# A change to a kernel

A Trainium2 kernel in raw Bass. Each change is traced through the code before it is run; then its result is given, and at the end why.

## The inputs

From the reference program:

~~~python
kernel_name = 'mk_vit_tower_d2_tok_img768_r4_172b73'
~~~

The reference program's inputs, by name, type and shape:

~~~text
x: float32 [128, 3, 64, 64]
L0_tok_ln_gamma: float32 [3840]
L0_tok_ln_beta: float32 [3840]
L0_tok_W: float32 [192, 3840]
L0_tok_b: float32 [192]
L0_attn_w_qkv: float32 [576, 192]
L0_attn_b_qkv: float32 [576]
L0_attn_w_proj: float32 [192, 192]
L0_attn_b_proj: float32 [192]
L0_ffn_gate_w: float32 [192, 4]
L0_ffn_gate_b: float32 [4]
L0_ffn_gate_center: float32 [4]
L0_ffn_w1: float32 [4, 192, 768]
L0_ffn_b1: float32 [4, 768]
L0_ffn_w2: float32 [4, 768, 192]
L0_ffn_b2: float32 [4, 192]
L1_attn_w_key: float32 [512, 192]
L1_attn_w_value: float32 [512, 192]
L1_attn_w_query: float32 [512, 192]
L1_attn_w_gate: float32 [8, 192]
L1_attn_w_out: float32 [192, 512]
L1_ffn_w_fc: float32 [192, 6144]
L1_ffn_w_proj: float32 [6144, 192]
L1_ffn_w_gate: float32 [192, 8]
~~~

## The kernel

This version passes the check below. Parts that the changes do not touch are left out, as marked.

~~~python
from contextlib import ExitStack
import concourse.bass as bass
from concourse import mybir
F32 = mybir.dt.float32
BF16 = mybir.dt.bfloat16
I32 = mybir.dt.int32
I16 = mybir.dt.int16
U32 = mybir.dt.uint32
ALU = mybir.AluOpType
ACT = mybir.ActivationFunctionType
AX = mybir.AxisListType
IMGS, CH, SIDE = 128, 3, 64
PATCH = 16
GRID = SIDE // PATCH
NTOK = GRID * GRID
TOKS = IMGS * NTOK
DIM = 192
# ... lines 18 to 22 left out
HEADS, HD = 12, 16
# ... lines 24 to 28 left out
E0, E1 = 4, 8
HID = 768
HCH = HID // 128
UPW = HID + HID // 2
TILES0 = (TOKS + E0 * 127) // 128
TILES1 = (2 * TOKS + E1 * 127) // 128
NH1, DK1 = 8, 64
C_ID, C_TRI, C_ONE = 0, 128, 256
# ... lines 37 to 43 left out
C_END = C_SEG + E0 * 16 + E1 * 32
# ... lines 45 to 59 left out
def build(nc, x_strips, x_blocks, tok_w, tok_w_un, tok_gb, tok_b, consts, qkv_w, qkv_b, proj_w, proj_b,
          gate0_w, gate0_b, ffn0_a, ffn0_b, ffn0_2, ffn0_b2, lin_q, lin_kT, lin_vT, lin_oT, lin_gT,
          gate1_w, ffn1_a, ffn1_b, ffn1_2, rows0, rows1, made0, made1, out):
    with ExitStack() as ctx:
# ... lines 64 to 66 left out
        def sem(name):
            if name not in sems:
                sems[name] = ctx.enter_context(nc.semaphore(name))
            return sems[name]
        cst = sb("cst", [128, C_END])
        h = sb("h", [128, NTOK, DIM])
        xn = sb("xn", [128, NTOK, DIM])
# ... lines 74 to 77 left out
        def view(off, shape, dt=F32, parts=slice(0, 128)):
            words = 1
            for n in shape:
                words *= n
            if dt in (BF16, I16):
                words //= 2
            v = arena[parts, off:off + words]
            if dt != F32:
                v = v.bitcast(dt)
            if len(shape) == 2:
                v = v.rearrange("p (a b) -> p a b", a=shape[0])
            if len(shape) == 3:
                v = v.rearrange("p (a b c) -> p a b c", a=shape[0], b=shape[1])
            if len(shape) == 4:
                v = v.rearrange("p (a b c d) -> p a b c d", a=shape[0], b=shape[1], c=shape[2])
            return v
        ident = cst[:, C_ID:C_ID + 128]
# ... lines 95 to 133 left out
        F1 = dict(n=1, E=E1, sel=2, tiles=TILES1, rows=K1, w1a=ffn1_a, w1b=ffn1_b, w2=view(0, [E1 * HCH * DIM]),
                  seg=C_SEG + E0 * 16, src=rows1, made=made1)
        F0 = dict(n=0, E=E0, sel=1, tiles=TILES0, rows=K1 + 1, w1a=ffn0_a, w1b=ffn0_b, w2=view(f0_at, [E0 * HCH * DIM]),
                  seg=C_SEG, src=rows0, made=made0)
        b2_all = low.rearrange("p a b -> p (a b)")[:, 512:512 + E0 * DIM]
        up_at = f0_at + E0 * HCH * DIM
        w_up = view(up_at, [6, UPW])
        assert up_at + 6 * UPW <= 33024
        b1_rows = sb("b1_rows", [E0 * HCH, 128])
        b1_all = sb("b1_all", [128, E0 * HCH])
        gate_w0 = [sb("gate0_w0", [128, E0]), sb("gate1_w0", [128, E1])]
        gate_w1 = [sb("gate0_w1", [128, E0]), sb("gate1_w1", [128, E1])]
        gate_c = sb("gate_c", [128, E0])
        gate_neg = [[sb(f"gate{n}_neg{c}", [rows, E]) for c, rows in enumerate((128, K1))] for n, E in enumerate((E0, E1))]
        gate_b = sb("gate_b", [128, E0])
        rt = sb("rt", [128, 1664])
        from_i = sb("from_i", [128, 40], I32)
        to_i = sb("to_i", [128, 40], I32)
        iota_bf = sb("iota_bf", [128, 128], BF16)
        below_bf, ones_bf = sb("below_bf", [128, 128], BF16), sb("ones_bf", [128, 128], BF16)
        te_i = sb("te_i", [1, 4, 40], I32)
        pk = sb("pk", [128, 2, NTOK])
        xnf = xn[:].rearrange("p a b -> p (a b)")
        hT = xnf[:, 2 * HID:4 * HID].rearrange("p (a b) -> p a b", a=2)
        sT = xnf[:, 0:1536].rearrange("p (a b) -> p a b", a=6)
# ... lines 159 to 164 stand in the diff
        wkT0 = view(at, [512]); at += 512
        wkT1 = view(at, [512]); at += 512
        wvT0 = view(at, [512]); at += 512
        wvT1 = view(at, [512]); at += 512
        woT = view(at, [4, DIM]); at += 4 * DIM
        wgT0 = view(at, [8]); at += 8
        wgT1 = view(at, [8]); at += 8
        wgx0 = view(at, [8, 16]); at += 128
        wgx1 = view(at, [8, 16]); at += 128
        k0bd = view(at, [4, 32]); at += 128
        v0bd = view(at, [4, 32]); at += 128
        A0 = view(at, [128]); at += 128
        A1 = view(at, [128]); at += 128
        Bo = view(at, [DIM]); at += DIM
        PT = view(at, [TOKS]); at += TOKS
        ltmp = view(at, [64]); at += 64
        first0 = view(at, [NTOK]); at += NTOK
        first1 = view(at, [NTOK]); at += NTOK
# ... lines 183 to 211 left out
        S = view(12288, [16, HEADS * 16]); S_odd = view(18432, [16, HEADS * 16])
# ... lines 213 to 225 left out
        ps = ctx.enter_context(nc.psum_tensor("ps", [128, 8, 512], F32))
# ... lines 227 to 232 left out
        def o1_of(tq):
            return o1[:, 4 * tq:4 * tq + 4, :].rearrange("p j (h d) -> p h j d", h=HEADS)
        half_ps = [ps[:, b:b + 3, :].rearrange("p a b -> p (a b)") for b in (0, 5)]
        block = ctx.enter_context(nc.Block())
        def sum_ps(name, j):
            return ps[:, SUM_AT[name] + j // 2, DIM * (j % 2):DIM * (j % 2) + DIM]
        def tok_ps(t):
            return sum_ps(f"y{t // GRID}", t % GRID)
        def of_row(x, i):
            return x.rearrange("p (b t) -> p b t", t=NTOK)[:, :, 4 * i:4 * i + 4]
        def of_keys(kk, which, i):
            return kk.rearrange("p x (s a t) -> p x s a t", s=4, a=2)[:, :, which, :, 4 * i:4 * i + 4]
        def of_pairs(ap, odd):
            return ap.rearrange("p (x o a t) -> p x o a t", o=2, a=2, t=ap.shape[1] // IMGS)[:, :, odd]
        def turn_bank(stage, i):
            return 2 * (i % 2) + (2 if stage == 3 else 0)
        def xT1_half(stage, i):
            r = 64 * (i % 2) if stage == 2 else 0
# ... lines 251 to 256 stand in the diff
            return ps[:, 4, at:at + E], ps[0:K1, 4, at + E:at + 2 * E]
        def lg_of(n, E):
            return logit_ps(n)[:, :, 0, :]
        def logit_ps(n):
            banks = (ps[:, 4:8, :].rearrange("p a b -> p (a b)"), ps[:, 1, :])[n]
            return banks.rearrange("p (t r e) -> p t r e", t=NTOK, e=(E0, E1)[n])
        def repeated(ap, width):
            n = ap.shape[1]
            return ap.unsqueeze(1).to_broadcast([ap.shape[0], width // n, n])
        def qk_ps(n, parts):
            return ps[parts, QK_BANKS[n], :]
        @block.sync
        def _(sp):
            def weights_in(b):
                if inner(b):
                    sp.dma_start(w_un[:, 3 * b:3 * b + 3, :], tok_w_un[:, 3 * b:3 * b + 3, :]).then_inc(sem(f"w_in{b}"), 16)
                for P in range(2):
                    k = w_chunk(P, b)
# ... lines 275 to 320 left out
            def rows_out(F):
                for i in range(4):
                    sp.wait_ge(sem("xn_act"), 4 * (1 + F["n"]) + i + 1)
                    sp.dma_start(F["src"].rearrange("(b t) c -> b t c", t=NTOK)[:, 4 * i:4 * i + 4, :],
# ... lines 325 to 338 left out
            def outputs_in(F):
# ... lines 340 to 344 left out
                per = F["sel"] * NTOK // pieces
                for i in range(pieces):
                    r = slice(per * i, per * (i + 1))
                    sp.dma_start(got[n][:, r, :], made[:, r, :]).then_inc(sem(f"back_{i}"), 16)
# ... lines 349 to 354 left out
            for c in range(2):
                sp.wait_ge(sem("h_row"), c + 1)
                sp.dma_start(made0[0:TOKS, :].rearrange("(b t) c -> b t c", t=NTOK)[:, 8 * c:8 * c + 8, :],
                             h[:, 8 * c:8 * c + 8, :]).then_inc(sem("made_set"), 16)
            rows_out(F0)
            up_weights(F0)
            for dst, src in ((wqn, lin_q), (wkT0, lin_kT[0:128]), (wkT1[0:K1], lin_kT[128:DIM]), (wvT0, lin_vT[0:128]),
                             (wvT1[0:K1], lin_vT[128:DIM]), (woT, lin_oT), (wgT0, lin_gT[0:128]), (wgT1[0:K1], lin_gT[128:DIM])):
                sp.dma_start(dst, src).then_inc(sem("lin_in"), 16)
            outputs_in(F0)
            for k in range(6):
                sp.wait_ge(sem("a_ps0"), 2 * (TILES0 - (TILES0 - 1 - k) % 6))
                weights_of(F1, k, HID * k)
            for e in range(0, E1, 2):
                a, b = e * HCH * DIM, (e + 2) * HCH * DIM
                sp.dma_start(F1["w2"][:, a:b], ffn1_2[:, a:b]).then_inc(sem("ffn_in1"), 16)
            rows_out(F1)
            up_weights(F1)
# ... lines 373 to 378 stand in the diff
        def _(pool):
            steps = [0]
            def link(ins):
                steps[0] += 1
                ins.then_inc(sem("pool_step"), 1)
                pool.wait_ge(sem("pool_step"), steps[0])
            pool.memset(xT1[K1:128, :], 1.0).then_inc(sem("pool_set"), 1)
            pool.wait_ge(sem("pool_set"), 1)
            link(pool.memset(wnat[96:128, 5:7, :], 0.0))
            for w in gate_w1:
                pool.memset(w[K1:128], 0.0).then_inc(sem("pool_set"), 1)
            pool.memset(wnat[64:128, 4, :], 0.0).then_inc(sem("pool_set"), 1)
            pool.wait_ge(sem("pool_set"), 4)
            pool.wait_ge(sem("w_row"), 1)
            for n, (P, b) in enumerate(TRIPLES + [(None, 0), (None, 1)]):
                half = slice(3 * (n % 2), 3 * (n % 2) + 3)
                if n < 8:
                    k = w_chunk(P, b)
# ... lines 397 to 434 left out
        def _(act):
            steps = [0]
            def link(ins):
                steps[0] += 1
                ins.then_inc(sem("act_step"), 1)
                act.wait_ge(sem("act_step"), steps[0])
            act.wait_ge(sem("gb_in"), 16)
            for P, b in TRIPLES:
                k = w_chunk(P, b)
                act.wait_ge(sem(f"w_in{b}"), 48 if inner(b) else 32)
                for c in range(k, k + 3):
                    ins = act.activation(wg[:, c, :], w_sh[:, c, :], ACT.Copy, scale=gb[:, c:c + 1])
                ins.then_inc(sem("wg_scaled"), 1)
            for n, (P, b) in enumerate(TRIPLES + [(None, 0), (None, 1)]):
                if n >= 4:
                    act.wait_ge(sem("beta_added"), n - 3)
                for c in range(3):
                    src, col = (w_un[:, 3 * b + c, :], 54 + 3 * b + c) if P is None else (w_sh[:, w_chunk(P, b) + c, :], 30 + w_chunk(P, b) + c)
                    ins = act.activation((prod if n > 1 else sum_b)[:, 3 * (n % 2) + c, :], src, ACT.Copy, scale=gb[:, col:col + 1])
                ins.then_inc(sem("beta_scaled"), 1)
            act.wait_ge(sem("tok_bc_ps"), 1)
            act.activation(tok_bc[:], ps[:, 4:6, 0:DIM], ACT.Copy).then_inc(sem("tok_bc_ready"), 1)
# ... lines 457 to 469 left out
            def turned(n):
                i = TOK_ROWS[n]
                act.wait_ge(sem("xT_ps"), n + 1)
                for x, rws, off in ((xT0, slice(0, 128), 0), (xT1, slice(0, K1), 1)):
                    if n < 3 or off == 0:
                        act.activation(of_row(x[rws], i), ps[rws, TURN_AT[i] + off, :].rearrange("p (j b) -> p b j", j=4),
                                       ACT.Copy).then_inc(sem(f"xT{off}_ready"), 1)
                if n % 2:
                    act.activation(x_high[:, n // 2].rearrange("p (b j) -> p b j", j=4),
                                   ps[0:K1, TURN_AT[i] + 1, :].rearrange("p (j b) -> p b j", j=4), ACT.Copy).then_inc(sem("x_high"), 1)
# ... lines 480 to 484 left out
            for t in range(5):
                ins = act.activation(wnat[:, t, :], wnat[:, t, :], ACT.Copy, scale=stat[:, 80 + t:81 + t])
            ins.then_inc(sem("wfq_ready"), 1)
            act.wait_ge(sem("wT_ps"), 1)
            act.activation(wT0[:, 0:512], ps[:, 6, :], ACT.Copy)
            act.activation(wT0[:, 512:576], ps[:, 7, 0:64], ACT.Copy).then_inc(sem("wT_ready"), 1)
            for half in range(2):
                ins = act.activation(wT1[64 * half:64 * half + 64, 0:384], ps[0:K1, 2, 0:384], ACT.Copy)
            ins.then_inc(sem("wT_ready"), 1)
            act.activation(wT1[0:K1, 384:512], ps[0:K1, 2, 384:512], ACT.Copy)
            act.activation(wT1[0:K1, 512:576], ps[0:K1, 3, 0:64], ACT.Copy).then_inc(sem("wT_ready"), 1)
            def transposed(stage):
                for i in range(4):
                    bank = turn_bank(stage, i)
                    act.wait_ge(sem("xT_ps"), 4 * stage + i + 1)
                    act.activation(xT0[:, 512 * i:512 * i + 512], ps[:, bank, :], ACT.Copy).then_inc(sem("xT0_ready"), 1)
                    act.activation(xT1_half(stage, i), ps[0:K1, bank + 1, :], ACT.Copy).then_inc(sem("xT1_ready"), 1)
# ... lines 502 to 513 left out
            def values(start, end):
                for n in range(12 + start, 12 + end):
                    act.wait_ge(sem("qkv_ps"), n + 1)
                    act.activation(v_sb[:, 2 * (n - 12):2 * (n - 12) + 2, :],
                                   ps[:, V_BANKS[n - 12], 0:2 * DIM].rearrange("p (a b) -> p a b", a=2),
                                   ACT.Copy, scale=0.5).then_inc(sem("v_act"), 1)
            def scores(g):
                act.wait_ge(sem("s_ps"), g + 1)
                src = ps[:, 4 * (g % 2):4 * (g % 2) + 3, :].rearrange("p r (a t c) -> p a t r c", a=2, t=4)
                for odd, (dst, mask) in enumerate(((S, mask_a), (S_odd, mask_b))):
                    ins = act.activation(dst[:, 4 * g:4 * g + 4, :].rearrange("p t (r c) -> p t r c", r=3), src[:, odd], ACT.Copy, scale=mask)
# ... lines 525 to 542 left out
            for c in range(2):
                for x, col in ((0, 69 + 16 + c), (1, 96 + c), (2, 98 + c)):
                    act.activation(wrow[:, c, x, :], ones[0:96, :], ACT.Copy, scale=stat[0:96, col:col + 1])
            act.wait_ge(sem("gate_in"), 96)
            for n in range(2):
                act.activation(gate_neg[n][0][:], gate_w0[n][:], ACT.Copy, scale=-1 / DIM)
                ins = act.activation(gate_neg[n][1][:], gate_w1[n][0:K1], ACT.Copy, scale=-1 / DIM)
# ... lines 550 to 557 left out
            def on_diagonal(j, part):
                act.wait_ge(sem("r_ready"), 1)
                b = part_of[part][1]
                act.activation(vbd[:, b, j, :], v_rows[:, b], ACT.Copy, scale=stat[:, 244 + j:245 + j]).then_inc(sem("v_act"), 1)
            def powers(part):
                act.wait_ge(sem("q_ready"), part + 1)
                act.activation(half_ps[part].bitcast(I32), nq[:, part_of[part][0]], ACT.Copy,
# ... lines 565 to 573 left out
            def thirds(part):
                act.wait_ge(sem("ratio"), part + 1)
                c = part_of[part][0]
                act.activation(Ee[:, c], Ee[:, c].bitcast(I32), ACT.Copy, scale=4 / 3).then_inc(sem("thirds"), 1)
# ... lines 578 to 596 left out
            for n in range(2):
                g0, g1 = gate_ps(n)
                act.activation(gate_w0[n][:], g0, ACT.Copy)
                ins = act.activation(gate_w1[n][0:K1], g1, ACT.Copy)
            ins.then_inc(sem("gate_out"), 1)
            act.wait_ge(sem("o_read"), 1)
            act.activation(o_first, half_ps[0], ACT.Copy).then_inc(sem("o_copied"), 1)
# ... lines 604 to 611 left out
            for tq in range(4):
                act.wait_ge(sem("aqT_ps"), tq + 1)
                act.activation(turned_to(aqT1[0:K1], tq), turned_from(ps[0:K1, 6 + tq % 2, :].bitcast(BF16)[:, 0:512]),
                               ACT.Copy).then_inc(sem("aq_act"), 1)
# ... lines 616 to 620 left out
            def hot_rows(F):
                hot = in_tile(F)
                act.wait_ge(sem("hot"), F["n"] + 1)
                act.activation(hot[:, :, 1, :], hot[:, :, 0, :], ACT.Copy, scale=cst[:, C_P:C_P + 1]).then_inc(sem("hot_rows"), 1)
                act.activation(stat[:, 499:500], cst[:, C_P:C_P + 1], (ACT.Gelu, ACT.Gelu_apprx_tanh)[F["n"]])
            def gelus(F):
                n, N = F["n"], F["tiles"]
                def tile(k, u):
                    at_least(act, sem(f"b_ps{n}"), k - 1)
                    if n == 0:
                        e = act.value_load(te_i[0:1, 3, bass.ds(k, 1)], min_val=0, max_val=(E0 - 1) * HCH)
# ... lines 632 to 652 left out
            gelus(F0)
            transposed(2)
            act.wait_ge(sem("near_xn"), 6)
            for t in range(NTOK // 2):
                ins = act.activation(h[:, t, :], h[:, t, :], ACT.Identity, bias=stat[:, 480 + t:481 + t], scale=stat[:, 448 + t:449 + t])
            ins.then_inc(sem("h_plus"), 1)
            act.wait_ge(sem("lin_ab"), 1)
            def blocks(rws, bank):
                return ps[rws, bank, :].rearrange("p (c s) -> p c s", c=4)[:, :, 0:32]
            act.activation(A0.rearrange("p (c s) -> p c s", c=4), blocks(slice(0, 128), 0), ACT.Copy)
            for n in range(2):
                ins = act.activation(A1[64 * n:64 * n + 64].rearrange("p (c s) -> p c s", c=4), blocks(slice(0, K1), 1), ACT.Copy)
            ins.then_inc(sem("lin_a"), 1)
            act.wait_ge(sem("exp_in"), 1)
            act.activation(stat[:, 501:502], stat[:, 500:501], ACT.Exp, scale=-1.0).then_inc(sem("exp_out"), 1)
            transposed(3)
            act.wait_ge(sem("exp_in"), 2)
            d16 = rt[:, 432:448]
            act.activation(d16, d16, ACT.Exp).then_inc(sem("exp_out"), 1)
# ... lines 672 to 677 stand in the diff
                for _ in range(count):
                    pe.transpose(ps[:, bank, 0:128], ones, ident)
            def transposes(i):
                pe.wait_ge(sem("xn_ready"), i + 1)
                pe.wait_ge(sem("xn_act"), i + 1)
                row = TOK_ROWS[i]
                bank = TURN_AT[row]
                if i == 1:
                    pe.wait_ge(sem("xT0_ready"), 1)
                    pe.wait_ge(sem("xT1_ready"), 1)
                for j in range(4):
                    pe.transpose(ps[:, bank, 128 * j:128 * j + 128], xn[:, 4 * row + j, 0:128], ident)
                for j in range(4):
                    mm = pe.transpose(ps[0:K1, bank + 1, 128 * j:128 * j + 128], xn[:, 4 * row + j, 128:DIM], ident)
                mm.then_inc(sem("xT_ps"), 1)
            def turn_rows(stage, i, ready):
                pe.wait_ge(sem("h_row"), ready)
                if i >= 2:
# ... lines 696 to 698 left out
                for j in range(4):
                    pe.transpose(ps[:, bank, 128 * j:128 * j + 128], h[:, 4 * i + j, 0:128], ident)
                for j in range(4):
                    mm = pe.transpose(ps[0:K1, bank + 1, 128 * j:128 * j + 128], h[:, 4 * i + j, 128:DIM], ident)
                mm.then_inc(sem("xT_ps"), 1)
            def logits(F, i):
# ... lines 705 to 710 left out
                for t in range(4 * i, 4 * i + 4):
                    cols = slice(128 * t, 128 * t + 128)
                    pe.matmul(lg[:, t, :], xT0[:, cols], repeated(gate_w0[n][:], width), start=True, stop=False, skip_group_check=True)
                    mm = pe.matmul(lg[:, t, :], xT1[:, cols], repeated(gate_w1[n][:], width), start=False, stop=True, skip_group_check=True)
                if i == 3:
                    mm.then_inc(sem("lg_ps"), 1)
            def spread(n, bank, turn_bank):
                pe.wait_ge(sem("mm_ready"), n + 1)
                pe.transpose(ps[0:2, turn_bank, 384:512], stat[:, 0:2], ident).then_inc(sem("mmT_ps"), 1)
# ... lines 720 to 725 left out
            def part(name, j, strip, rows, w, b, c):
                left[name, j] -= 1
                mm = pe.matmul(sum_ps(name, j), xs[rows, strip, 2 * j + b, 128 * c:128 * c + 128], w[rows],
                               start=(name, j // 2) not in opened, stop=left[name, j] == 0, skip_group_check=True)
                opened.add((name, j // 2))
                return mm
# ... lines 732 to 745 left out
            def turned_weights(c, kw):
                for t in range(5):
                    nr = 128 if t < 4 else 64
                    o = ps[0:kw.stop - kw.start, 6 - 4 * c + t // 4, 128 * (t % 4):128 * (t % 4) + nr]
                    mm = pe.transpose(o, wnat[0:nr, t, kw], ident[0:nr, 0:nr])
                return mm
            for n, (name, strip, P) in enumerate((("y0", 1, 1), ("y3", 3, 0), ("m2", 2, 2), ("y1", 1, 0), ("y2", 3, 1))):
# ... lines 753 to 760 left out
                for b in COLS:
# ... lines 762 to 779 left out
                    for c, j in columns(b):
                        w = w_row[:, 3 * (b + 1) + c, :] if P == 2 else w_of(P, b, c)
                        mm = part(name, j, strip, slice(0, 128), w, b, c)
                mm.then_inc(sem("tok_ps"), 1)
# ... lines 784 to 794 left out
            def main_rows(n):
# ... lines 796 to 799 left out
                else:
                    for key in (1, 0):
                        for odd in range(2):
                            o = qk_ps(n, slice(64 * odd, 64 * odd + 64))[:, 256 * (1 - key):256 * (1 - key) + 256]
                            pe.matmul(o, wT0[:, 256 + 64 * key:320 + 64 * key], of_pairs(xT0, odd)[:, :, :, 4 * QK_ROWS[g]:4 * QK_ROWS[g] + 4],
                                      start=key == 1, stop=False, skip_group_check=True)
            def left_rows(n):
# ... lines 807 to 813 left out
                else:
                    for key in (1, 0):
                        for m, (rows, x, i) in enumerate(own):
                            for odd in range(2):
                                o = qk_ps(n + m, slice(64 * odd, 64 * odd + 64))[:, 256 * (1 - key):256 * (1 - key) + 256]
                                mm = pe.matmul(o, wT1[rows, 256 + 64 * key:320 + 64 * key], of_pairs(x, odd)[:, :, :, 4 * i:4 * i + 4],
                                               start=False, stop=True, skip_group_check=True)
                            if key == 0:
                                mm.then_inc(sem("qkv_ps"), 1)
# ... lines 823 to 834 left out
            def values(start, end):
                for n in range(start, end):
# ... lines 837 to 840 left out
                    for u in range(2):
# ... lines 842 to 844 left out
                        mm = pe.matmul(o, xT1[0:K1 + 1, cols], wT1[0:K1 + 1, 384:576], start=False, stop=True)
                    mm.then_inc(sem("qkv_ps"), 1)
            def scores(g):
# ... lines 848 to 853 left out
                for tl in range(4):
                    for j in range(4):
                        col = 128 * (4 * g + tl) + 32 * j
                        low, high, own = slice(0, 64), slice(64, 128), slice(64 * (j % 2), 64 * (j % 2) + 64)
                        for r, (rows, q, k) in enumerate(((low, q0, kk0[:, col // 32]), (high, q0, kk0[:, col // 32]), (own, q1, kk1[:, col // 64]))):
                            at = col if r < 2 else col // 64 * 32
                            o = ps[32 * j:32 * j + 32, 4 * (g % 2) + r, :].rearrange("p (a t s m) -> p a t s m", a=2, t=4, s=4)[:, :, tl]
                            mm = pe.matmul(o.rearrange("p a s m -> p s a m"), q[rows, at:at + 32],
                                           k[rows].rearrange("p (s a m) -> p s a m", s=4, a=2), start=True, stop=True, skip_group_check=True)
                mm.then_inc(sem("s_ps"), 1)
# ... lines 864 to 883 left out
            for c in range(2):
                for n, o in enumerate((ps[:, 4, 0:DIM], ps[:, 4, DIM:2 * DIM], ps[:, 3, DIM:2 * DIM])):
                    pe.matmul(o[:, 96 * c:96 * c + 96], wrow[:, c, n, :], ident[0:96, 0:96], start=True, stop=True)
            for n in range(2):
                for x, (o, rows, w) in enumerate(zip(gate_ps(n), (128, K1), (gate_w0[n], gate_w1[n]))):
                    pe.matmul(o, ident[0:rows, 0:rows], w[0:rows], start=True, stop=False, skip_group_check=True)
                    pe.matmul(o, ones[:, 0:rows], gate_neg[n][0][:], start=False, stop=False, skip_group_check=True)
                    pe.matmul(o, ones[0:K1, 0:rows], gate_neg[n][1][:], start=False, stop=True, skip_group_check=True)
            pe.transpose(ps[:, 4, 400:400 + E0 * HCH], b1_rows[:], ident[0:E0 * HCH, 0:E0 * HCH]).then_inc(sem("wp_ps"), 1)
            pe.wait_ge(sem("v_act"), 8)
            for tq in range(4):
# ... lines 895 to 897 left out
                for hd in range(HEADS):
                    for tt in range(4):
                        T = 4 * tq + tt
                        mm = pe.matmul(o[32 * tt:32 * tt + 32, 64 * hd:64 * hd + 64], wTr[:, T * HEADS + hd, :],
                                       vbd[:, T * HEADS + hd].rearrange("p j d -> p (j d)"), start=True, stop=True, skip_group_check=True)
                mm.then_inc(sem("o_ps"), 1)
# ... lines 904 to 908 left out
            for tq in range(4):
# ... lines 910 to 915 left out
                for j in range(4):
                    mm = pe.transpose(psb[6 + tq % 2][0:K1, 128 * j:128 * j + 128], aq[:, 4 * tq + j, 128:DIM], identb)
                mm.then_inc(sem("aqT_ps"), 1)
# ... lines 919 to 922 left out
            a0 = aqT0.rearrange("p (b t) -> p b t", t=NTOK)
            a1 = aqT1[0:K1 + 3].rearrange("p (b t) -> p b t", t=NTOK)
            for t in range(NTOK):
                o = ps[:, t // 2, DIM * (t % 2):DIM * (t % 2) + DIM]
                pe.matmul(o, a0[:, :, t], wpT0[:], start=True, stop=False)
                mm = pe.matmul(o, a1[:, :, t], wpT1[:], start=False, stop=True)
                if t % 2:
                    mm.then_inc(sem("p_ps"), 1)
            spread(2, 6, 7)
            def router(F):
# ... lines 933 to 939 left out
                keep_clock((14, 28)[n], 3)
                pe.wait_ge(sem("hot"), n + 1)
                pe.wait_ge(sem("hot_rows"), n + 1)
                for c in range(16 * F["sel"]):
                    if c % 4 == 0:
                        pe.wait_ge(sem("placed"), 4 * n + c // 4 + 1)
                    mm = pe.matmul(ps[:, 7, 0:2 * F["tiles"]], place[:, c, :], in_tile(F)[:, c].rearrange("p a k -> p (a k)"),
                                   start=(c == 0), stop=(c == 16 * F["sel"] - 1))
                mm.then_inc(sem("inverse_ps"), 1)
            def experts(F):
                n, N, rows = F["n"], F["tiles"], F["rows"]
                def turn(k, u, j):
                    pe.wait_ge(sem(f"sx_in{u}"), 16 * (j + in_first(n, u, 6)) + 16)
                    at_least(pe, sem(f"x_out{n}"), k)
                    pe.transpose(ps[:, 0, 0:128], sx[:, u, 0:128], ident)
                    pe.transpose(ps[0:K1, 0, 128:256], sx[:, u, 128:DIM], ident).then_inc(sem(f"x_ps{n}"), 1)
                def up(k, u, j):
# ... lines 957 to 959 left out
                    for c in range(HCH):
                        pe.matmul(ps[:, up_bank(u, c // 3), 128 * (c % 3):128 * (c % 3) + 128], w_up[:, u, 128 * c:128 * c + 128],
                                  sT[:, u, 0:128], start=(c % 3 == 0), stop=False, skip_group_check=True)
                def rest(u):
                    for c in range(3):
                        cols = slice(128 * c, 128 * c + 128)
                        w = w_up[:, u, HID + 128 * c:HID + 128 * c + 128]
                        m0 = pe.matmul(ps[:, up_bank(u, 0), cols], w[0:64], sT[0:64, u, 128:256], start=False, stop=True,
                                       skip_group_check=True)
                        m1 = pe.matmul(ps[:, up_bank(u, 1), cols], w[64:128], sT[64:128, u, 128:256], start=False, stop=True,
                                       skip_group_check=True)
                    m0.then_inc(sem(f"a_ps{n}"), 1)
                    m1.then_inc(sem(f"a_ps{n}"), 1)
                def expert_of(k):
                    return pe.value_load(te_i[0:1, 1, bass.ds(k, 1)], min_val=0, max_val=(F["E"] - 1) * HCH * DIM)
                def down(k, u, e2):
                    last = isinstance(k, int) and k >= N - 2
                    pe.wait_ge(sem(f"g_out{n}"), k + 1)
                    at_least(pe, sem(f"y_out{n}"), k - last)
                    for c in range(HCH):
                        mm = pe.matmul(ps[:, result_bank(k, N), 0:DIM], hT[:, u % 2, 128 * c:128 * c + 128], F["w2"][:, bass.ds(e2 + DIM * c, DIM)],
                                       start=(c == 0), stop=(c == HCH - 1))
                    mm.then_inc(sem(f"b_ps{n}"), 1)
# ... lines 983 to 1004 left out
                keep_clock(28, 3)
# ... lines 1006 to 1010 left out
                pe.wait_ge(sem(f"ffn_in{n}"), 32 if n == 0 else 16 * E1 // 2)
# ... lines 1012 to 1016 left out
            keep_clock(18)
# ... lines 1018 to 1027 left out
            last = TILES0 - 1
            pe.wait_ge(sem(f"y_st0{last % 3}"), 16 * (last // 3 + 1))
            keep_clock(16)
            for i in range(4):
                pe.wait_ge(sem(f"back_{i}"), 16)
                turn_rows(2, i, 2)
            keep_clock(18)
            pe.wait_ge(sem("near_xn"), 6)
            pe.matmul(ps[:, 6, 384:416], ones[0:1, :], stat[0:1, 464:496], start=True, stop=True).then_inc(sem("first_ps"), 1)
            pe.wait_ge(sem("xT0_ready"), 12)
            pe.wait_ge(sem("xT1_ready"), 12)
            pe.wait_ge(sem("lin_in"), 128)
            pe.wait_ge(sem("lin_set"), 1)
            pe.wait_ge(sem("first_x"), 1)
            for bank, w0, w1 in ((4, wkT0, wkT1), (5, wvT0, wvT1)):
                for c in range(4):
                    o = ps[:, bank, 128 * c:128 * c + 128].rearrange("p (r t) -> p r t", t=NTOK)
                    pe.matmul(o, w0[:, 128 * c:128 * c + 128], repeated(first0, 128), start=True, stop=False)
                    mm = pe.matmul(o, w1[:, 128 * c:128 * c + 128], repeated(first1, 128), start=False, stop=True)
                mm.then_inc(sem("lin_kv"), 1)
            o = ps[:, 6, 0:128].rearrange("p (r t) -> p r t", t=NTOK)
            pe.matmul(o, wgx0.rearrange("p a b -> p (a b)"), repeated(first0, 128), start=True, stop=False)
            pe.matmul(o, wgx1.rearrange("p a b -> p (a b)"), repeated(first1, 128), start=False,
                      stop=True).then_inc(sem("lin_kv"), 1)
            pe.wait_ge(sem("lin_bd"), 1)
            for cols, rws, bank in ((slice(0, 128), slice(0, 128), 0), (slice(128, DIM), slice(0, K1), 1)):
                for c in range(4):
                    mm = pe.matmul(ps[rws, bank, 128 * c:128 * c + 128].rearrange("p (r s) -> p r s", s=32), wqn[:, c, cols],
                                   repeated(k0bd[:, c, :], 128), start=True, stop=True, skip_group_check=True)
            mm.then_inc(sem("lin_ab"), 1)
            pe.wait_ge(sem("lin_bd"), 2)
            for c in range(4):
                mm = pe.matmul(ps[32 * c:32 * c + 32, 7, 0:DIM], v0bd[:, c, :], woT[:, c, :], start=True, stop=True)
            mm.then_inc(sem("lin_ab"), 1)
            pe.wait_ge(sem("lin_a"), 1)
            for half in range(2):
                for n in range(2):
                    tb = 2 * half + n
                    pe.matmul(ps[:, 2 + tb, :], A0, xT0[:, 512 * tb:512 * tb + 512], start=True, stop=False)
                for n in range(2):
                    tb, rws = 2 * half + n, slice(64 * n, 64 * n + 64)
                    pe.matmul(ps[:, 2 + tb, :], A1[rws], xT1[rws, 512 * tb:512 * tb + 512], start=False,
                              stop=True).then_inc(sem("lin_s"), 1)
            def out_products(i):
                pe.wait_ge(sem("lin_p"), i + 1)
                for t in range(4 * i, 4 * i + 4):
                    if t >= 6 and t % 2 == 0:
                        pe.wait_ge(sem("h_row"), 2 + t // 2 - 2)
                    mm = pe.matmul(lin_ps(t), PT[:, 128 * t:128 * t + 128], Bo, start=True, stop=True)
                    if t % 2:
                        mm.then_inc(sem("lin_o"), 1)
            out_products(0)
            out_products(1)
            turn_rows(3, 0, 4)
            out_products(2)
            pe.wait_ge(sem("lin_p"), 4)
            turn_rows(3, 1, 6)
            out_products(3)
            logits(F1, 0)
            turn_rows(3, 2, 8)
            turn_rows(3, 3, 10)
            logits(F1, 1)
            logits(F1, 2)
# ... lines 1091 to 1096 stand in the diff
            def link(ins):
                steps[0] += 1
                ins.then_inc(sem("dve_step"), 1)
                dve.wait_ge(sem("dve_step"), steps[0])
            def rsqrt(y, v, a, b):
                link(dve.tensor_scalar(a.bitcast(U32), v.bitcast(U32), 1, None, ALU.logical_shift_right))
                link(dve.tensor_scalar(y.bitcast(I32), a.bitcast(I32), -1.0, float(0x5F3759DF), ALU.mult, ALU.add))
                for _ in range(3):
                    link(dve.scalar_tensor_tensor(a, y, -0.5, y, ALU.mult, ALU.mult))
                    link(dve.tensor_tensor(b, a, v, ALU.mult))
                    link(dve.scalar_tensor_tensor(y, b, 1.5, y, ALU.add, ALU.mult))
            def layer_norm(i, rows=1):
                n = 4 * rows
                at = 16 if rows == 1 else 288
                st = stat[:, at:at + 6 * n].rearrange("p (a b) -> p a b", a=n)
                mv = stat[:, at + 6 * n:at + 8 * n].rearrange("p (a b) -> p a b", a=n)
                for j in range(n):
                    ins = dve.bn_stats(st[:, j], h[:, 4 * i + j, :])
# ... lines 1115 to 1129 left out
            st = stat[:, 288:384].rearrange("p (a b) -> p a b", a=NTOK)
# ... lines 1131 to 1134 left out
            def layer_norms(ins):
                mv = stat[:, 384:416].rearrange("p (a b) -> p a b", a=NTOK)
# ... lines 1137 to 1139 left out
                for t in range(NTOK):
# ... lines 1141 to 1228 left out
            def projection_rows():
# ... lines 1230 to 1234 left out
                link(dve.tensor_copy(identb_sb[:], ident))
# ... lines 1236 to 1275 left out
            for r in (1, 2):
                for j in range(GRID):
                    t = 4 * r + j
                    ins = dve.scalar_tensor_tensor(h[:, t, :], sum_ps("m2", j), y[:, t:t + 1], h[:, t, :], ALU.mult, ALU.add)
# ... lines 1280 to 1282 left out
            def left_over(g):
# ... lines 1284 to 1288 left out
                dve.tensor_scalar(q1.rearrange("p (x a t) -> p x a t", a=2, t=NTOK)[:, :, :, 4 * i:4 * i + 4], halves[:, 1], qk_b[:, 2:3],
# ... lines 1290 to 1324 left out
            def level_scalars(n, tops, cols, bank, turn_bank, meanwhile=None):
# ... lines 1326 to 1332 left out
                dve.tensor_scalar(stat[0:2, 4:6], ident[0:2, 0:2], stat[0:2, 2:3], None, ALU.mult).then_inc(sem("mm_diag"), 1)
# ... lines 1334 to 1428 left out
            def projection_copies():
# ... lines 1430 to 1433 left out
                dve.tensor_copy(b1_all[:], ps[:, 4, 400:400 + E0 * HCH])
# ... lines 1435 to 1478 left out
            def choose(oh, p, most, ge, idx, E):
                iota = cst[:, C_IOTA:C_IOTA + E].unsqueeze(1).to_broadcast([128, NTOK, E])
                link(dve.tensor_reduce(most, p, AX.X, ALU.max))
                link(dve.tensor_tensor(ge, p, most.unsqueeze(2).to_broadcast([128, NTOK, E]), ALU.is_ge))
                link(dve.scalar_tensor_tensor(ge, ge, -8.0, iota, ALU.mult, ALU.add))
                link(dve.tensor_reduce(idx, ge, AX.X, ALU.min))
                return dve.scalar_tensor_tensor(oh, iota, 8.0, idx.unsqueeze(2).to_broadcast([128, NTOK, E]),
                                                ALU.subtract, ALU.is_equal)
            def route(F):
# ... lines 1488 to 1498 left out
                if n == 0:
                    link(dve.tensor_tensor(lg, lg_of(n, E), stat[:, 464:480].unsqueeze(2).to_broadcast([128, NTOK, E]), ALU.mult))
                    link(dve.tensor_tensor(lg, lg, gate_b[:].unsqueeze(1).to_broadcast([128, NTOK, E]), ALU.add))
# ... lines 1502 to 1557 left out
                if n == 0:
                    dve.tensor_scalar(te_i[0:1, 2, 0:N], rt[0:1, 1600:1600 + N], float(DIM), None, ALU.mult)
                    dve.tensor_scalar(te_i[0:1, 3, 0:N], rt[0:1, 1600:1600 + N], float(HCH), None, ALU.mult)
                dve.tensor_scalar(te_i[0:1, 1, 0:N], rt[0:1, 1600:1600 + N], float(HCH * DIM), None,
# ... lines 1562 to 1566 left out
                if n:
                    dve.wait_ge(sem("exp_out"), 2)
                    link(dve.tensor_scalar(c16, d16, 1.0, None, ALU.add))
                    link(dve.reciprocal(pk[:, 0, :], c16))
                    dve.tensor_tensor(pk[:, 1, :], d16, pk[:, 0, :], ALU.mult)
            def copies(F):
# ... lines 1573 to 1578 left out
                    dve.tensor_copy(sT[64:128, u, 128:256], ps[0:64, 0, 128:256]).then_inc(sem(f"x_out{n}"), 1)
                def result(k, u, j):
                    if n == 0:
                        e = dve.value_load(te_i[0:1, 2, bass.ds(k, 1)], min_val=0, max_val=(E0 - 1) * DIM)
                    dve.wait_ge(sem(f"b_ps{n}"), k + 1)
                    at_least(dve, sem(f"y_st{n}{u % 3}"), 32 * j + 16 * (u // 3))
                    if n == 0:
                        ins = dve.tensor_tensor(yo[:, u % 3], ps[:, result_bank(k, N), 0:DIM], b2_all[:, bass.ds(e, DIM)], ALU.add)
                    else:
                        ins = dve.tensor_copy(yo[:, u % 3], ps[:, result_bank(k, N), 0:DIM])
                    ins.then_inc(sem(f"y_out{n}"), 1)
                def step(k, u, j):
                    for b in range(3):
                        if not isinstance(k, int) or k + 3 + b < N:
                            turned(k + 3 + b, (u + 3 + b) % 6)
                        result(k + b, u + b, j)
                if n == 0:
                    dve.wait_ge(sem("ffn_in0"), 32)
                dve.wait_ge(sem(f"tiles_ready{n}"), 1)
# ... lines 1598 to 1603 stand in the diff
            layer_norms(ins)
            dve.wait_ge(sem("near_xn"), 5)
            route(F0)
            copies(F0)
            dve.wait_ge(sem("lin_in"), 128)
            dve.memset(k0bd, 0.0)
            dve.memset(v0bd, 0.0)
            dve.tensor_copy(wgx0, wgT0.unsqueeze(2).to_broadcast([128, 8, 16]))
            for w in (wkT1, wvT1, wgx1, first1):
                dve.memset(w[K1:128], 0.0)
            dve.tensor_copy(wgx1[0:K1], wgT1[0:K1].unsqueeze(2).to_broadcast([K1, 8, 16]))
            mean = ltmp[:, 16:20]
            link(dve.tensor_reduce(mean, wqn, AX.X, ALU.add))
            link(dve.tensor_scalar(mean, mean, -1 / DIM, None, ALU.mult))
            dve.tensor_tensor(wqn, wqn, mean.unsqueeze(2).to_broadcast([128, 4, DIM]), ALU.add).then_inc(sem("lin_set"), 1)
            for i in range(4):
                dve.wait_ge(sem(f"back_{i}"), 16)
                ins = ln_stats(4 * i, 4 * i + 4)
            layer_norms(ins)
            def plus_normed(start, end):
                for t in range(start, end):
                    ins = dve.tensor_scalar(h[:, t, :], h[:, t, :], stat[:, 448 + t:449 + t], stat[:, 480 + t:481 + t], ALU.mult, ALU.add)
                ins.then_inc(sem("h_plus"), 1)
            dve.wait_ge(sem("xT0_ready"), 12)
            dve.wait_ge(sem("xT1_ready"), 12)
            dve.wait_ge(sem("first_ps"), 1)
            fy, fm = ps[:, 6, 384:400], ps[:, 6, 400:416]
            dve.tensor_tensor(first0, xT0[:, 0::128], fy, ALU.mult)
            for n in range(2):
                r = slice(64 * n, 64 * n + 64)
                def odd(x):
                    return x.rearrange("p (m n j) -> p m n j", m=2, n=2)[:, :, n, :]
                ins = dve.tensor_tensor(odd(first1[0:K1]), odd(xT1[r, 0::128]), odd(fy[r]), ALU.mult)
            link(ins)
            dve.tensor_tensor(first0, first0, fm, ALU.add)
            dve.tensor_tensor(first1[0:K1], first1[0:K1], fm[0:K1], ALU.add).then_inc(sem("first_x"), 1)
            dve.wait_ge(sem("near_xn"), 6)
            plus_normed(8, 12)
            dve.wait_ge(sem("lin_set"), 1)
            for n, bd in enumerate((k0bd, v0bd)):
                dve.wait_ge(sem("lin_kv"), n + 1)
                for half in range(2):
                    r = slice(64 * half, 64 * half + 64)
                    ins = dve.tensor_copy(bd[r, :, 16 * half:16 * half + 16], ps[r, 4 + n, :].rearrange("p (c s) -> p c s", c=4)[:, :, 0:16])
                ins.then_inc(sem("lin_bd"), 1)
            dve.wait_ge(sem("lin_kv"), 3)
            link(dve.tensor_tensor(ltmp[:, 0:16], ps[:, 6, 0:16], cst[:, C_SEL:C_SEL + 16], ALU.mult))
            dve.tensor_reduce(stat[:, 500:501], ltmp[:, 0:16], AX.X, ALU.add).then_inc(sem("exp_in"), 1)
            plus_normed(12, 16)
            dve.wait_ge(sem("exp_out"), 1)
            link(dve.tensor_scalar(stat[:, 502:503], stat[:, 501:502], 1.0, None, ALU.add))
            link(dve.reciprocal(stat[:, 503:504], stat[:, 502:503]))
            dve.wait_ge(sem("lin_ab"), 2)
            link(dve.tensor_scalar(Bo, ps[:, 7, 0:DIM], stat[:, 503:504], None, ALU.mult))
            for tb in range(4):
                dve.wait_ge(sem("lin_s"), tb + 1)
                dec = cst[:, C_DEC + 4 * tb:C_DEC + 4 * tb + 4].unsqueeze(2).to_broadcast([128, 4, 128])
                dve.tensor_tensor(PT[:, 512 * tb:512 * tb + 512].rearrange("p (t b) -> p t b", t=4),
                                  ps[:, 2 + tb, :].rearrange("p (t b) -> p t b", t=4), dec, ALU.mult).then_inc(sem("lin_p"), 1)
            dve.wait_ge(sem("h_plus"), 3)
            for b in range(8):
                dve.wait_ge(sem("lin_o"), b + 1)
                for t in range(2 * b, 2 * b + 2):
                    ins = dve.scalar_tensor_tensor(h[:, t, :], lin_ps(t), stat[:, 464 + t:465 + t], h[:, t, :], ALU.mult, ALU.add)
                ins.then_inc(sem("h_row"), 1)
                if b:
                    dve.wait_ge(sem("h_row"), 2 + b)
                    ln_stats(2 * b - 2, 2 * b)
            dve.wait_ge(sem("h_row"), 10)
            layer_norms(ln_stats(14, 16))
            dve.wait_ge(sem("near_xn"), 7)
            route(F1)
# ... lines 1676 to 1686 stand in the diff
    c = np.zeros((128, C_END), np.float32)
    p = np.arange(128)
    c[:, C_ID:C_ID + 128] = np.eye(128)
    c[:, C_TRI:C_TRI + 128] = p[:, None] < p[None, :]
    c[:, C_ONE:C_ONE + 128] = 1
    c[:, C_PA] = p // 16 % 2 == 0
    c[:, C_PB] = p // 16 % 2 == 1
    c[:, C_KE] = (p // 16 % 2 == 0) * HD ** -0.5
    c[:, C_KO] = (p // 16 % 2 == 1) * HD ** -0.5
    s, t = p[:, None] % NTOK, np.arange(NTOK)[None, :]
    c[:, C_DEC:C_DEC + NTOK] = np.where(s < t, 0.1 * 0.95 ** np.maximum(t - 1 - s, 0), 0)
    c[:, C_SEL:C_SEL + NTOK] = s == t
    c[:, C_IOTA:C_IOTA + 8] = np.arange(8)
    c[:, C_TILE:C_TILE + 40] = np.arange(40)
    c[:, C_P] = p
    c[:, C_P + 1] = TOKS + 1 + p
    c[:, C_P + 2] = 2 * TOKS + 1 + p
    c[:, C_IOTA128:C_IOTA128 + 128] = p[None, :]
    seg = np.ones((E0 * 16 + E1 * 32,))
# ... lines 1706 to 1709 left out
def lay_out(inputs):
# ... lines 1711 to 1742 left out
    d["ffn0_2"] = a["L0_ffn_w2"].reshape(E0, HCH, 128, DIM).transpose(2, 0, 1, 3).reshape(128, -1)
# ... lines 1744 to 1749 left out
    up = a["L1_ffn_w_fc"].reshape(DIM, HID, E1).transpose(0, 2, 1).reshape(DIM, E1 * HID)
    d["ffn1_a"], d["ffn1_b"] = up[:128], up[128:]
    d["ffn1_2"] = a["L1_ffn_w_proj"].reshape(HCH, 128, DIM, E1).transpose(1, 3, 0, 2).reshape(128, -1)
    return {k: np.ascontiguousarray(v) for k, v in d.items()}
def kernel(**inputs):
# ... lines 1755 to 1759 left out
    args["out"] = nc.dram_tensor("out", (IMGS, NTOK, DIM), F32, kind="ExternalOutput").ap()
    for n, tiles in enumerate((TILES0, TILES1)):
        args[f"rows{n}"] = nc.dram_tensor(f"rows{n}", (TOKS, DIM), F32).ap()
# ... lines 1763 to 1766 left out
~~~

## The check

Each version is built for the chip and then run in the instruction-level simulator with its race detector on. The run must end, and the outputs must be finite and agree with the reference within bounds. A version can fail by a data race, a semaphore race, a deadlock, NaN or inf, wrong values, a read of memory that it has not written, or a refusal by the build. The simulator fills memory that was never written with NaN and refuses most reads of bytes that still belong to an earlier tile.

## Change 1, to the kernel above

~~~diff
--- before.py
+++ after.py
@@ -159,6 +159,7 @@
         sx = xT0[:, 0:6 * DIM].rearrange("p (a b) -> p a b", a=6)
         yo = xT0[:, 6 * DIM:9 * DIM].rearrange("p (a b) -> p a b", a=3)
         got = [h[:], view(0, [2 * NTOK, DIM])]
+        shares = view(E1 * HCH * DIM, [NTOK, 128])
         place = xT0[:].bitcast(BF16).rearrange("p (c r) -> p c r", r=128)
         at = E1 * HCH * DIM
         wqn = view(at, [4, DIM]); at += 4 * DIM
@@ -251,6 +252,8 @@
             return xT1[r:r + K1, 512 * i:512 * i + 512]
         def lin_ps(t):
             return ps[:, (6, 7, 0)[t // 2 % 3], DIM * (t % 2):DIM * (t % 2) + DIM]
+        def sum_of(i):
+            return ps[:, 1 + i // 2, DIM * (i % 2):DIM * (i % 2) + DIM]
         def gate_ps(n):
             at = 432 + 16 * n
             E = (E0, E1)[n]
@@ -373,6 +376,7 @@
             outputs_in(F1)
             for i, (a, b) in enumerate(STORES):
                 sp.wait_ge(sem("h_final"), b // 2)
+                sp.wait_ge(sem("h_summed"), b // 2)
                 sp.dma_start(out[:, a:b, :], h[:, a:b, :]).then_inc(sem("out_done"), 16)
             sp.wait_ge(sem("out_done"), 16 * len(STORES))
         @block.gpsimd
@@ -672,6 +676,9 @@
             all_norms(1)
             hot_rows(F1)
             gelus(F1)
+            for i in range(8):
+                act.wait_ge(sem("sum_ps"), i + 1)
+                act.activation(h[:, 2 * i + 1, :], sum_of(i), ACT.Copy).then_inc(sem("h_summed"), 1)
         @block.tensor
         def _(pe):
             def keep_clock(count, bank=7):
@@ -1091,6 +1098,19 @@
             logits(F1, 3)
             router(F1)
             experts(F1)
+            pe.wait_ge(sem("shares"), 1)
+            for i in range(8):
+                pe.matmul(sum_of(i), ident, h[:, 2 * i + 1, :], start=(i % 2 == 0), stop=False, skip_group_check=True)
+            last = TILES1 - 1
+            pe.wait_ge(sem(f"y_st1{last % 3}"), 16 * (last // 3 + 1))
+            keep_clock(24, 5)
+            for i in range(8):
+                pe.wait_ge(sem(f"back_{i}"), 32 if i < 4 else 16)
+                for s in range(2):
+                    mm = pe.matmul(sum_of(i), shares[:, 2 * i + s, :], got[1][:, 2 * (2 * i + 1) + s, :], start=False, stop=(s == 1),
+                                   skip_group_check=True)
+                mm.then_inc(sem("sum_ps"), 1)
+                keep_clock(2, 5)
         @block.vector
         def _(dve):
             steps = [0]
@@ -1598,6 +1618,10 @@
                 dve.wait_ge(sem(f"rows_out{n}"), 64)
                 for k in range(3):
                     turned(k, k)
+                if n:
+                    for i in range(NTOK):
+                        ins = dve.tensor_scalar(shares[:, i, :], ident, pk[:, i % 2, i - i % 2 + 1:i - i % 2 + 2], None, ALU.mult)
+                    ins.then_inc(sem("shares"), 1)
                 triples_of(dve, N, step)
                 if N % 3:
                     result(N - 1, (N - 1) % 6, (N - 1) // 6)
@@ -1676,11 +1700,9 @@
             copies(F1)
             for i in range(8):
                 dve.wait_ge(sem(f"back_{i}"), 32 if i < 4 else 16)
-                for s in range(2):
-                    for t in range(2 * i, 2 * i + 2):
-                        ins = dve.scalar_tensor_tensor(h[:, t, :], got[1][:, 2 * t + s, :], pk[:, s, t:t + 1], h[:, t, :], ALU.mult, ALU.add)
-                    if s == 0:
-                        link(ins)
+                t = 2 * i
+                link(dve.scalar_tensor_tensor(h[:, t, :], got[1][:, 2 * t, :], pk[:, 0, t:t + 1], h[:, t, :], ALU.mult, ALU.add))
+                ins = dve.scalar_tensor_tensor(h[:, t, :], got[1][:, 2 * t + 1, :], pk[:, 1, t:t + 1], h[:, t, :], ALU.mult, ALU.add)
                 ins.then_inc(sem("h_final"), 1)
 def constants():
     import numpy as np
~~~

### Trace

1. The hunks in order:
- `shares`: arena view at word 9216, 16×128 fp32, ending at 11264.
- `sum_of(i)`: bank `1 + i // 2`, columns 0:192 for even i and 192:384 for odd i.
- SP: an added wait on `h_summed` before each store.
- ACT: eight copies from `sum_of(i)` into `h[:, 2i+1, :]`, waiting on `sum_ps`, incrementing `h_summed`.
- PE: wait `shares`, eight seed matmuls of odd h rows, wait on `y_st1`, warming transposes in bank 5, then eight pairs of matmuls on `back_i`, each pair incrementing `sum_ps`.
- DVE in `copies(F1)`: sixteen diagonals into `shares`, incrementing `shares`.
- DVE tail: only even rows remain; the odd-row operations go.

2. Space. `E1 * HCH * DIM` is 8·6·192 = 9216, and `w2` of F1 ends exactly there. `got[1]` is 32·192 = 6144 words, ending at 6144. Neither touches `shares`. The view lies over `wqn` (9216 to 9984), `wkT0` (to 10496), `wkT1` (to 11008) and the head of `wvT0`. Are these still read? Their last readers are the `lin_kv` and `lin_ab` matmuls, and DVE has waited `lin_kv` 3 and `lin_ab` 2 before `copies(F1)`. They are dead. The routing scratch `rt` is an SBUF tensor of its own, not in the arena. No SBUF is added.

3. Values of the diagonals. For i=0 the scalar is `pk[:, 0, 1]`, for i=1 `pk[:, 1, 1]`, for i=7 `pk[:, 1, 7]`, for i=15 `pk[:, 1, 15]`. So slot 2m+s holds share s of row 2m+1. PE uses `shares[:, 2 * i + s, :]` with `got[1][:, 2 * (2 * i + 1) + s, :]`: for i=0, got rows 2 and 3, as the removed code used for t=1; for i=7, rows 30 and 31, for t=15. A diagonal lhsT is its own transpose, so each image is scaled by its own share. Shapes are 128×128 against 128×192, all fp32. Correct.

4. Is `pk` complete when DVE reads it as a pointer scalar? Its last write, `dve.tensor_tensor(pk[:, 1, :], ...)`, is not linked, and the Trainium skill's VectorE page warns that a same-engine read after write can be stale without a semaphore. Three `turned` calls come between. `turned(0)` increments `x_out1` after the pk write in DVE's strict FIFO; PE's `turn(1)` has `at_least(pe, sem(f"x_out{n}"), k)` and then increments `x_ps1`. The matching DVE wait in `turned` is on a left-out line, but the tile copied out of bank 0 has to be waited for there. That chain runs through PE and back, with other DVE work between as well. Closed on what is printed.

5. Seeds. `pe.wait_ge(sem("shares"), 1)` covers DVE's diagonals and, being later in DVE, the linear-layer updates of h, for which DVE also waited `h_row` 10. Odd rows have no writer between. Start flags: i=0 clears bank 1 and writes columns 0:192; i=1 has start False, finds its bits clear and overwrites 192:384. The same holds for i=2/3 through 6/7 in banks 2 to 4. Later products accumulate. No clear comes after a partial sum exists, and bank 5 takes the warming transposes. Accumulation is right.

6. Do seeds meet expert readers in banks 1 to 4? `down` waits `g_out1` k+1, so at the last tile ACT has finished every Gelu read. DVE may still be reading the last result banks; `result_bank` is left out, so no finding can rest on that. Bank 5 warming follows `pe.wait_ge(sem(f"y_st1{last % 3}"), ...)`, past DVE's last result.

7. Deadlock. DVE's `shares` increment comes before `triples_of` and depends on tiles 0 to 2 being turned. PE waits for it after its whole expert loop. ACT waits `sum_ps` 1 to 8 and PE increments it eight times. `h_summed` reaches 8 and SP waits `b // 2`, at most 8. `back_i` reaches 32 for i<4 (16 from F0, 16 from F1) and 16 otherwise, matching PE's waits. No cycle; the thresholds are met.

8. h hazards at the end. DVE writes only even rows and ACT only odd. ACT's write of row 1 follows `sum_ps` 1, which follows PE's seed read in program order. SP waits for both counts before a store. Closed.

9. PSUM between PE and ACT. After i=0, `mm.then_inc(sem("sum_ps"), 1)` releases ACT, which reads `sum_of(0)`: bank 1, columns 0:192, all partitions. PE runs `keep_clock(2, 5)`, waits only `back_1`, then writes `sum_of(1)`: bank 1, columns 192:384, the same quadrants. Is there a PE wait on ACT's read? None: `h_summed` is waited on by SP alone. `back_1` comes from a DMA that does not depend on that copy. The warming transposes give time, but no order.

10. Other trips. After i=1 ACT reads bank 1 and PE goes to bank 2: safe. After i=2, ACT reads bank 2 while i=3 writes bank 2. After i=6, ACT reads bank 4 while i=7 writes bank 4. Four unordered pairs. The Trainium skill's PSUM page states that a TensorE write and a ScalarE read in one bank and quadrant collide even at disjoint columns, and that guarding goes by bank. The removed DVE code read no PSUM. Elsewhere `lin_o` and `p_ps` are incremented only once both rows of a bank are finished (`if t % 2`), and that care is missing from `sum_ps`.

11. Weighing. Arithmetic, counts, the pk chain and the flags hold. What is left open is ACT's copy from a half-finished bank beside PE's next matmul into its other half, in banks 1 to 4, with no semaphore from ACT to PE. Disjoint columns do not excuse it. Whether it is met depends on bank-level checking, so a pass stays possible. The forecast is a PSUM bank conflict, first at bank 1 between i=0 and i=1.

Verdict before the run: it fails with a data race (chance of passing: 40 in 100).

### Result

The version failed with a data race.

~~~text
PsumBankConflict: PSUM bank conflict (core 0): PE WRITE(ps) and the earlier Activation READ(ps) both use PSUM bank 1, partitions 0-31, and nothing orders them: the earlier instruction is Activation instruction #430 and engine PE is only synchronized with Activation instructions through #429.
Prior Instruction I-3082 : ACT Activation wait:S[sum_ps]>=1 out=[dt.float32@h_set+192:[[3072, 128], [1, 192]]] in=[dt.float32@ps_set+512:[[4096, 128], [1, 192]], 0, 1, 0] func=ActivationFunctionType.Copy  update:S[h_summed]++1
Current Instruction I-7142 :  PE Matmult wait:S[back_1]>=32 out=[dt.float32@ps_set+704:[[4096, 128], [1, 192]]] in=[dt.float32@arena_set+1152:[[33024, 128], [1, 192]], dt.float32@arena_set+9472:[[33024, 128], [1, 128]]] start_tensor_calc=False stop_tensor_calc=False tile_size=(128, 128) tile_position=(0, 0) 
~~~

## Trying a fix

Steps 9 and 10 found it. Activation #430, I-3082, reads `sum_of(0)` in bank 1 on `sum_ps` 1. PE's I-7142 writes `sum_of(1)` there on `back_1` alone. Banks 2 to 4 share the slip. `sum_ps` has to mark a finished bank, as `lin_o` does.

~~~diff
--- before.py
+++ after.py
@@ -678,5 +678,5 @@
             gelus(F1)
             for i in range(8):
-                act.wait_ge(sem("sum_ps"), i + 1)
+                act.wait_ge(sem("sum_ps"), i // 2 + 1)
                 act.activation(h[:, 2 * i + 1, :], sum_of(i), ACT.Copy).then_inc(sem("h_summed"), 1)
         @block.tensor
@@ -1110,5 +1110,6 @@
                     mm = pe.matmul(sum_of(i), shares[:, 2 * i + s, :], got[1][:, 2 * (2 * i + 1) + s, :], start=False, stop=(s == 1),
                                    skip_group_check=True)
-                mm.then_inc(sem("sum_ps"), 1)
+                if i % 2:
+                    mm.then_inc(sem("sum_ps"), 1)
                 keep_clock(2, 5)
         @block.vector
~~~

PE now raises `sum_ps` four times, after the last product into each of banks 1 to 4, and ACT waits for 1, 1, 2, 2, 3, 3, 4, 4. PE writes no released bank again, since the warming goes to bank 5. `h_summed` still reaches 8 for the stores, so no wait starves. The seeds ran before the reported conflict. What remains is a hidden fault in the later products or stores, a small risk. Chance of passing: 90 in 100.

The patched version passed the check.

The pass confirms that releasing ACT once per finished bank orders all four pairs, and that the stores still get their eight counts. The patch cures the fault and keeps the change; it was not run on a chip. It gives up the overlap of ACT's even-i copy with PE's product for the next i. A PE wait on `h_summed` before each odd i would order the pairs too, at another place.

## Why change 1 failed

The deciding rule is that PSUM accesses of two engines must be ordered whenever they share a bank and a 32-partition quadrant, even at disjoint columns. It comes from the message and the Trainium skill's PSUM page. Before the change the tail added the shares on DVE from SBUF, so no bank was shared there.

If the two accesses overlap on a chip, the page measures `PSUM_COLLISION`, mostly with wrong read data. This kernel's timing on a chip was not run.

The trace in hindsight. The forecast was right. Step 9 decided it by looking for a PE wait on ACT's read and finding none, and step 10 rightly extended it to four pairs.

The first run settles step 11's doubt whether the check goes by bank, and stops at the first pair, so it does not show the other three. Step 4 rested partly on the left-out wait in `turned`, step 6 left `result_bank` open, and step 7 took its store and `back_i` counts from left-out lines. The patched version passed with all of that unchanged, so the check found no fault there, nor in the diagonals and flags of steps 3 and 5 and the thresholds of step 7 that the patch kept; it replaced those of `sum_ps`.

To carry over. When a change packs two PSUM results into one bank on the same 32-partition quadrants and signals a reader on another engine after each, check that the writer waits for the first read before it writes the second, or signal only when both are finished, since disjoint columns do not separate TensorE from ScalarE or VectorE.
